# A change to a kernel

A Trainium2 kernel in raw Bass. Each change is traced through the code before it is run; then its result is given, and at the end why.

## The inputs

From the reference program:

~~~python
kernel_name = 'mk_metaformer_d1_conv_nchw128_b10ce7'
~~~

The reference program's inputs, by name, type and shape:

~~~text
x: float32 [2, 128, 64, 64]
L0_conv_b1_offw: float32 [2, 128, 1, 1]
L0_conv_b1_offb: float32 [2]
L0_conv_b1_modw: float32 [1, 128, 1, 1]
L0_conv_b1_modb: float32 [1]
L0_conv_b1_regw: float32 [256, 128, 1, 1]
L0_conv_b1_gng: float32 [256]
L0_conv_b1_gnb: float32 [256]
L0_conv_b2_offw: float32 [2, 128, 1, 1]
L0_conv_b2_offb: float32 [2]
L0_conv_b2_modw: float32 [1, 128, 1, 1]
L0_conv_b2_modb: float32 [1]
L0_conv_b2_regw: float32 [256, 128, 1, 1]
L0_conv_b2_gng: float32 [256]
L0_conv_b2_gnb: float32 [256]
L0_conv_b3_offw: float32 [18, 128, 3, 3]
L0_conv_b3_offb: float32 [18]
L0_conv_b3_modw: float32 [9, 128, 3, 3]
L0_conv_b3_modb: float32 [9]
L0_conv_b3_regw: float32 [256, 128, 3, 3]
L0_conv_b3_gng: float32 [256]
L0_conv_b3_gnb: float32 [256]
L0_conv_b4_offw: float32 [98, 128, 7, 7]
L0_conv_b4_offb: float32 [98]
L0_conv_b4_modw: float32 [49, 128, 7, 7]
L0_conv_b4_modb: float32 [49]
L0_conv_b4_regw: float32 [256, 128, 7, 7]
L0_conv_b4_gng: float32 [256]
L0_conv_b4_gnb: float32 [256]
L0_conv_pool_w: float32 [256, 128, 1, 1]
L0_conv_pool_gng: float32 [256]
L0_conv_pool_gnb: float32 [256]
L0_conv_fuse_w: float32 [128, 1280, 1, 1]
L0_conv_fuse_gng: float32 [128]
L0_conv_fuse_gnb: float32 [128]
L0_ffn_sigma: float32 [16]
L0_ffn_phi: float32 [4096, 16]
L0_ffn_M_u: float32 [4, 3, 128, 128]
L0_ffn_M_phi_plus: float32 [4, 16, 128, 128]
L0_ffn_M_phi_minus: float32 [4, 16, 128, 128]
L0_ffn_log_weights: float32 [4]
L0_ffn_gumbel: float32 [4]
~~~

## The kernel

This version passes the check below. Parts that the changes do not touch are left out, as marked.

~~~python
import concourse.bass as bass
from concourse import mybir
from contextlib import ExitStack
B, C, H, W = 2, 128, 64, 64
HW = H * W
O = 256
TAPS = 49 + 9 + 1 + 1
BRANCHES = ((0, 49), (49, 9), (58, 1), (59, 1))
NBR = len(BRANCHES)
PAD = 3
HP = H + 2 * PAD
TS = H + 3
TROWS = TS * TS
CH = 512
GI = HW // CH
XR = 2 * HP + 28
HR = CH // W + 2 * PAD
NG = B * GI
RING = 6
# ... lines 20 to 22 left out
BS = 64
# ... lines 24 to 27 left out
NFC = 2 * (NBR + 1)
# ... lines 29 to 45 left out
def stage_normalise(nc, x, table, ident, eps6, xsum, xn_dram, w_om, wom):
    ctx = ExitStack()
    with ctx:
# ... lines 49 to 51 left out
        xg = [sb(f"xg{h}", [C, CH]) for h in range(LNB)]
# ... lines 53 to 59 left out
        ps_x = [ctx.enter_context(nc.psum_tensor(f"ps_x{h}", [128, 4, C], F32)) for h in range(LNB)]
        ps_n = [ctx.enter_context(nc.psum_tensor(f"ps_n{h}", [128, CH], F32)) for h in range(LNB)]
# ... lines 62 to 83 left out
        def _(pool):
            for h in range(LNB):
                pool.dma_start(xg[h][:, :], x[0, :, h * CH:h * CH + CH]).then_inc(x_loaded[h], 16)
            pool.memset(zero[:], 0.0).then_inc(zero_set, 1)
            pool.memset(xnpad[:], 0.0).then_inc(pad_zeroed, 1)
            with pool.Fori(1, NK) as k:
                for h in range(LNB):
                    pool.wait_ge(x_turned, k * LNB + h + 1)
                    pool.sem_inc(gate, 1)
                    pool.dma_start(xg[h][:, :], x[bass.ds(k // IK, 1), :, bass.ds((k % IK) * (LNB * CH) + h * CH, CH)]
                                   .rearrange("b c n -> (b c) n")).then_inc(x_loaded[h], 16)
        @block.sync
        def _(sp):
# ... lines 97 to 108 left out
            with sp.Fori(0, B) as b:
                with sp.Fori(0, IK) as i:
                    for h in range(LNB):
                        sp.wait_ge(xn_ready, (b * IK + i) * LNB + h + 1 + LNB)
                        for half in range(2):
                            src = xn[h][64 * half:64 * half + 64, :, :]
                            for slot, (dy, dx) in enumerate(((0, 0), (0, 1), (1, 0), (1, 1))):
                                y0 = b * TS + i * (8 * LNB) + (h * 8 + half + 2 - dy)
                                dst = tab2[bass.ds(y0, 4, step=2), 2 - dx:2 - dx + W, slot * C:(slot + 1) * C]
# ... lines 118 to 131 left out
                    last.then_inc(x_turned, 1)
                for h in range(LNB):
                    pe.wait_ge(xn_ready, k * LNB + h + 1 + LNB)
                    pe.wait_ge(xn_copied, k * LNB + h + 1)
                    for j in range(4):
                        last = nc.tensor.transpose(ps_n[h][:, 128 * j:128 * j + 128], xn[h][:, j, :], ident[:, :])
                    last.then_inc(xn_turned, 1)
        @block.vector
        def _(dve):
            dve.sem_inc(xn_ready, LNB)
            with dve.Fori(0, NK) as k:
                st = Steps(dve, dve_step, k * (2 * LNB))
                for h in range(LNB):
                    dve.wait_ge(x_turned, k * LNB + h + 1 + LNB)
                    for j in range(4):
                        last = nc.vector.bn_stats(stats[h][:, j, :], ps_x[h][:, j, :])
                    st.then(last)
                    dve.sem_inc(gate, 1)
                    for j in range(4):
                        last = nc.vector.bn_aggr(mv[h][:, j, :], stats[h][:, j, :])
                    last.then_inc(var_ready, 1)
                for h in range(LNB):
                    dve.wait_ge(sd_ready, k * LNB + h + 1)
                    st.then(nc.vector.reciprocal(rs[h][:, :], sd[h][:, :]))
                    dve.wait_ge(table_written[h], k * WR + WR)
                    dve.wait_ge(xn_turned, k * LNB + h + 1)
                    for j in range(4):
                        last = nc.vector.tensor_scalar(xn[h][:, j, :], ps_x[h][:, j, :], mv[h][:, j, 0:1],
                                                       rs[h][:, j:j + 1], ALU.subtract, ALU.mult)
                    last.then_inc(xn_ready, 1)
            dve.wait_ge(xn_copied, NG + LNB)
            for b in range(B):
                nc.vector.tensor_reduce(xsum[:, b:b + 1], xnpad[:, b * HP + PAD:b * HP + PAD + H, PAD:PAD + W],
                                        AX.XY, ALU.add)
        @block.scalar
        def _(act):
            act.sem_inc(xn_copied, LNB)
            act.wait_ge(pad_zeroed, 1)
            act.sem_inc(gate, 1)
            with act.Fori(0, B) as b:
                with act.Fori(0, IK) as i:
                    k = b * IK + i
                    for h in range(LNB):
                        act.wait_ge(var_ready, k * LNB + h + 1)
                        nc.scalar.activation(sd[h][:, :], mv[h][:, :, 1], ACT.Sqrt, bias=eps6[:, 0:1])\
                            .then_inc(sd_ready, 1)
                    for h in range(LNB):
                        act.wait_ge(xn_turned, k * LNB + h + 1 + LNB)
                        act.sem_inc(gate, 1)
                        nc.scalar.activation(
                            xnpad[:, bass.ds(b * HP + i * (8 * LNB) + h * 8 + PAD, 8), PAD:PAD + W],
                            ps_n[h][:, :].rearrange("p (y x) -> p y x", x=W), ACT.Copy).then_inc(xn_copied, 1)
            act.wait_ge(xn_copied, NG + LNB)
            act.dma_start(xn_dram, xnpad[:]).then_inc(xn_stored, 16)
            act.wait_ge(xn_stored, 16)
def stage_branches(nc, xn_dram, table, wom, base_om, bias_om, row_off, img_off, regw, ident, y_dram, ystats):
    ctx = ExitStack()
    with ctx:
        sb = lambda name, shape, dt=F32: ctx.enter_context(nc.sbuf_tensor(name, shape, dt))
        sem = lambda name: ctx.enter_context(nc.semaphore(name))
        pair = lambda name: [sem(f"{name}{h}") for h in range(2)]
        base = sb("base", [128, 3, TAPS])
        rowt = sb("rowt", [128, (NG + 1) * 4])
        imgt = sb("imgt", [128, (NG + 1) * 4])
        win = sb("win", [C, 7, HR, W])
        P = sb("P", [128, 3, TAPS])
        sg = sb("sg", [128, TAPS])
        pi = sb("pi", [128, 2, TAPS], I32)
        fl = sb("fl", [128, 2, TAPS])
        gt = sb("gt", [128, 2, TAPS])
        fr = sb("fr", [128, 2, TAPS])
        a = sb("a", [128, 2, TAPS])
        rowf = a[:, 0, :]
        idx_next = sb("idx_next", [128, TAPS, 4], I32)
        wts_next = sb("wts_next", [128, TAPS, 4, 2, 2])
        R = sb("R", [C, TAPS, O])
        idx = sb("idx", [128, TAPS, 4], I32)
        wts = sb("wts", [128, TAPS * 16])
        G = [sb(f"G{s}", [128, 4, 4 * C]) for s in range(RING)]
        acc = [sb(f"acc{h}", [128, 4, C]) for h in range(3)]
# ... lines 212 to 218 stand in the diff
        base_ready = sem("base_ready")
        win_loaded = sem("win_loaded")
        om_done = sem("om_done")
        om_read = sem("om_read")
        mod_ready = sem("mod_ready")
        sig_ready = sem("sig_ready")
        sig_used = sem("sig_used")
        step = sem("om_step")
        offsets_ready = sem("offsets_ready")
        handed = pair("handed")
        r_loaded = sem("r_loaded")
        gathered = [sem(f"gathered{s}") for s in range(RING)]
        first_corner = sem("first_corner")
        corner = sem("corner")
        blended = sem("blended")
        turned = sem("turned")
        copied = sem("copied")
        summed = sem("summed")
        evacuated = sem("evacuated")
        measured = sem("measured")
        stored = [sem(f"y_stored{h}") for h in range(3)]
        gate = sem("c_gate")
        SPLIT = TAPS // 2
        parts = ((0, SPLIT), (SPLIT, TAPS))
        TILE_STEPS = 11
        WINDOW_STEP = 4 * TILE_STEPS + 4
        block = ctx.enter_context(nc.Block())
        ends = [t0 + n for t0, n in BRANCHES]
        centre = 24
        conv_taps = sorted(range(49), key=lambda t: (t != centre, t))
        def columns(t):
            ky, kx = divmod(t, 7)
            if t == centre:
                return TAPS
            return 58 if 2 <= ky <= 4 and 2 <= kx <= 4 else 49
        @block.sync
        def _(sp):
            sp.dma_start(base[:], base_om).then_inc(params, 16)
            sp.dma_start(P[:], bias_om.rearrange("(a k) t -> a k t", a=1).to_broadcast([128, 3, TAPS]))\
                .then_inc(params, 16)
            sp.dma_start(rowt[:], row_off).then_inc(params, 16)
            sp.dma_start(imgt[:], img_off).then_inc(params, 16)
            for h in range(3):
                sp.sem_inc(stored[h], 16)
            def load_window(n, kx):
                row = n * (CH // W) + (n >> 3) * (2 * PAD)
                rows = xn_dram[:, 0:HR, kx:kx + W] if isinstance(n, int) and n == 0 else \
                    xn_dram[:, bass.ds(row, HR), kx:kx + W]
                sp.dma_start(win[:, kx, :, :], rows).then_inc(win_loaded, 16)
            def hand(u):
                lo, hi = parts[u]
                sp.dma_start(idx[:, lo:hi, :], idx_next[:, lo:hi, :]).then_inc(handed[u], 16)
                sp.dma_start(wts[:, 16 * lo:16 * hi], flat(wts_next[:])[:, 16 * lo:16 * hi]).then_inc(handed[u], 16)
            def store(g, br):
                sp.wait_ge(evacuated, g * NBR + (br + 3))
                sp.dma_start(y_dram[bass.ds(g, 1), br, :, :, :].rearrange("g h p n -> (g p) h n"),
                             yb[YB[br]][:, :, :]).then_inc(stored[YB[br]], 16)
            for kx in range(7):
                load_window(0, kx)
            sp.dma_start(R[:], regw).then_inc(r_loaded, 16)
            sp.wait_ge(offsets_ready, 1)
            for u in range(2):
                hand(u)
            for kx in range(7):
                load_window(1, kx)
            with sp.Fori(0, NG) as g:
                sp.wait_ge(offsets_ready, g + 2)
                for u in range(2):
                    sp.wait_ge(blended, g * TAPS + parts[u][1] + RING)
                    hand(u)
                    for kx in range(6) if u == 0 else (6,):
                        if u == 0:
                            sp.wait_ge(blended, g * TAPS + (WINDOW_STEP + 2 * kx + RING))
                        load_window(g + 2, kx)
                        if kx == 3:
                            store(g, 0)
                for br in range(1, NBR):
                    store(g, br)
            for h in range(3):
                sp.wait_ge(stored[h], 16 + 16 * YB.count(h) * NG)
            for h in range(2):
                sp.wait_ge(handed[h], 32 * (NG + 1))
            sp.wait_ge(win_loaded, 7 * 16 * (NG + 2))
        @block.gpsimd
        def _(pool):
            with pool.Fori(0, NG) as g:
                for k in range(TAPS):
                    if k in (0, SPLIT):
                        pool.wait_ge(handed[k // SPLIT], g * 32 + 32)
                        pool.sem_inc(gate, 1)
                    pool.wait_ge(blended, g * TAPS + k + 1)
                    pool.sem_inc(gate, 1)
                    for j in range(4):
                        pool.indirect_dma_start(G[k % RING][:, j, :], None, table,
                                                bass.IndirectOffsetOnAxis(ap=idx[:, k, j:j + 1], axis=0))\
                            .then_inc(gathered[k % RING], 16)
        def groups(eng, body, rows, weights, after):
            for j in range(4):
                rows(0, j)
                weights(0, j)
            eng.sem_inc(gate, 1)
            with eng.Fori(0, NG) as g:
                eng.wait_ge(handed[0], g * 32 + 32)
                eng.sem_inc(gate, 1)
                for lo, hi, tr, tw in ((0, 2, 0, None), (2, 3, None, 0), (3, 4, 1, None), (4, 5, None, 1), (5, 6, 2, None),
                                       (6, 7, None, 2), (7, 8, 3, 3), (8, 9, None, None)):
                    if lo == 5:
# ... lines 326 to 332 stand in the diff
                        weights(g + 1, tw)
# ... lines 334 to 340 stand in the diff
            act.sem_inc(evacuated, 2)
            def rows(n, j):
                m = n * 4 + j
                act.wait_ge(mod_ready, m + 1)
                act.wait_ge(sig_used, m + 1)
                nc.scalar.activation(sg[:, :], P[:, 2, :], ACT.Sigmoid).then_inc(sig_ready, 1)
            def weights(n, j):
                pass
# ... lines 349 to 358 stand in the diff
                n = g * TAPS + q * RING + i
# ... lines 360 to 380 stand in the diff
            dve.sem_inc(blended, RING)
            dve.sem_inc(measured, 2)
            dve.sem_inc(sig_used, 1)
            dve.wait_ge(params, 64)
            nc.vector.tensor_tensor(base[:], base[:], P[:], ALU.add).then_inc(base_ready, 1)
            dve.wait_ge(base_ready, 1)
            ROW_STEPS, WEIGHT_STEPS = 10, 4
            PER = ROW_STEPS + WEIGHT_STEPS
            def rows(n, j):
                m = n * 4 + j
                st = Steps(dve, step, m * PER)
                dve.wait_ge(om_done, m + 1)
                st.then(nc.vector.tensor_tensor(P[:], ps_o[j % 2][:, :, 0:TAPS], base[:], ALU.add))
                dve.sem_inc(om_read, 1)
                dve.sem_inc(mod_ready, 1)
                col = lambda t: t[:, m:m + 1] if isinstance(m, int) else t[:, bass.ds(m, 1)]
                st.then(nc.vector.tensor_scalar(P[:, 0, :], P[:, 0, :], col(rowt), 0.0, ALU.add, ALU.max))
                st.then(nc.vector.tensor_scalar(P[:, 0:2, :], P[:, 0:2, :], 0.0, float(H + 2), ALU.max, ALU.min))
                st.then(nc.vector.tensor_copy(pi[:], P[:, 0:2, :]))
                st.then(nc.vector.tensor_copy(fl[:], pi[:]))
                st.then(nc.vector.tensor_tensor(gt[:], fl[:], P[:, 0:2, :], ALU.is_gt))
                st.then(nc.vector.tensor_tensor(fl[:], fl[:], gt[:], ALU.subtract))
                st.then(nc.vector.tensor_tensor(fr[:], P[:, 0:2, :], fl[:], ALU.subtract))
                st.then(nc.vector.scalar_tensor_tensor(rowf, fl[:, 0, :], float(TS), fl[:, 1, :], ALU.mult, ALU.add))
                if j == 0 and not isinstance(n, int):
                    for u in range(2):
                        dve.wait_ge(handed[u], n * 32)
                st.then(nc.vector.tensor_scalar(idx_next[:, :, j], rowf, col(imgt), None, ALU.add))
                assert st.n == ROW_STEPS
            def weights(n, j):
                m = n * 4 + j
                st = Steps(dve, step, m * PER + ROW_STEPS)
                dve.wait_ge(sig_ready, m + 1)
                st.then(nc.vector.scalar_tensor_tensor(a[:, 1, :], sg[:], 2.0, fr[:, 0, :], ALU.mult, ALU.mult))
                st.then(nc.vector.scalar_tensor_tensor(a[:, 0, :], sg[:], 2.0, a[:, 1, :], ALU.mult, ALU.subtract))
                dve.sem_inc(sig_used, 1)
                for r in range(2):
                    last = nc.vector.tensor_tensor(wts_next[:, :, j, r, 1], a[:, r, :], fr[:, 1, :], ALU.mult)
                st.then(last)
                for r in range(2):
                    last = nc.vector.tensor_tensor(wts_next[:, :, j, r, 0], a[:, r, :], wts_next[:, :, j, r, 1],
                                                   ALU.subtract)
                st.then(last)
# ... lines 424 to 440 stand in the diff
                for br in brs:
                    dve.wait_ge(evacuated, g * NBR + br + 3)
                    dve.sem_inc(gate, 1)
                    for half in range(2):
                        last = nc.vector.bn_stats(ystats[:, 2 * br + half, bass.ds(g * 6, 6)],
                                                  yb[YB[br]][:, half, :])
                    last.then_inc(measured, 1)
            groups(dve, body, rows, weights, after)
            dve.wait_ge(measured, NBR * NG + 2)
        @block.tensor
        def _(pe):
            pe.sem_inc(turned, 3)
            pe.sem_inc(summed, 2)
            pe.sem_inc(om_read, 2)
            def convolve(n, j, lo, hi):
                m = n * 4 + j
                if lo == 0:
                    if j == 0:
                        pe.wait_ge(win_loaded, n * 112 + 112)
                    pe.wait_ge(om_read, m + 1)
                for t in conv_taps[lo:hi]:
                    ky, kx = divmod(t, 7)
                    last = nc.tensor.matmul(ps_o[j % 2][:, :, 0:columns(t)],
                                            win[:, kx, 2 * j + ky:2 * j + ky + 2, :].rearrange("c y x -> c (y x)"),
                                            wom[:, t, :, 0:columns(t)], start=(t == centre), stop=(t == conv_taps[-1]),
                                            skip_group_check=True)
                if hi == 49:
                    last.then_inc(om_done, 1)
            for j in range(4):
                convolve(0, j, 0, 49)
            pe.wait_ge(r_loaded, 16)
            with pe.Fori(0, NG) as g:
                def turn(k):
                    pe.wait_ge(blended, g * TAPS + k + 1 + RING)
                    for j in range(4):
                        last = nc.tensor.transpose(ps_t[k % 2][:, 128 * j:128 * j + 128], acc[k % 3][:, j, :], ident[:, :])
                    last.then_inc(turned, 1)
                def contract(k):
                    br = [k < e for e in ends].index(True)
# ... lines 480 to 488 stand in the diff
                    turn(k)
                    if k:
                        contract(k - 1)
                    j, i = divmod(k, TILE_STEPS)
                    if j < 4 and i:
                        share = lambda i: 49 * i // (TILE_STEPS - 1)
                        convolve(g + 1, j, share(i - 1), share(i))
                contract(TAPS - 1)
def group_affine(dve, act_sem, st, sq, var, sd, a, b, gm, gamma, beta, ready, nc):
    st.then(nc.vector.tensor_tensor(sq, gm[:, 0, :], gm[:, 0, :], ALU.mult))
    st.then(nc.vector.tensor_tensor(var, gm[:, 1, :], sq, ALU.subtract))
    st.then(nc.vector.tensor_scalar(var, var, 0.0, None, ALU.max))
    dve.sem_inc(ready, 1)
    dve.wait_ge(act_sem, 1)
    st.then(nc.vector.reciprocal(sd, sd))
    st.then(nc.vector.tensor_tensor(a, gamma, sd, ALU.mult))
    st.then(nc.vector.tensor_tensor(b, gm[:, 0, :], a, ALU.mult))
    st.then(nc.vector.tensor_tensor(b, beta, b, ALU.subtract))
def stage_fuse(nc, y_dram, ystats, xsum, pool_w, fuse_w, gnp, gnf, blk16, blk8, eps5, fu, fa, fb):
    ctx = ExitStack()
    with ctx:
        sb = lambda name, shape, dt=F32: ctx.enter_context(nc.sbuf_tensor(name, shape, dt))
        sem = lambda name: ctx.enter_context(nc.semaphore(name))
        pw = sb("pw", [C, O])
        fw = sb("fw", [128, NFC, C])
        gp = sb("gp", [128, 2, B, NFC])
        gf = sb("gf", [C, 2, B])
        mv = sb("mv", [128, B, 2 * NBR, 2])
        me = sb("me", [128, 2, B * NFC])
        gm = sb("gm", [128, 2, B * NFC])
        sq = sb("sq", [128, B * NFC])
        var = sb("var", [128, B * NFC])
        sd = sb("sd", [128, B * NFC])
        ya = sb("ya", [128, B * NFC])
        ybb = sb("ybb", [128, B * NFC])
        xmean = sb("xmean", [C, B])
        y5 = sb("y5", [128, B, 2])
        z5 = sb("z5", [128, 2, B])
        bias5 = sb("bias5", [C, B])
        YR = 4
        yin = [sb(f"yin{h}", [128, 2 * NBR, CH]) for h in range(YR)]
        fstats = sb("fstats", [C, NG * 6])
        fmv = sb("fmv", [C, B, 2])
        fme = sb("fme", [C, 2, B])
        fgm = sb("fgm", [C, 2, B])
        fsq = sb("fsq", [C, B])
        fvar = sb("fvar", [C, B])
        fsd = sb("fsd", [C, B])
        ps_s = ctx.enter_context(nc.psum_tensor("ps_s", [128, 2, 64], F32))
        ps_f = [ctx.enter_context(nc.psum_tensor(f"ps_f{h}", [C, CH], F32)) for h in range(YR)]
        params = sem("f_params")
        step = sem("f_step")
        xm_ready = sem("xm_ready")
        y5_ready = sem("y5_ready")
        me_ready = sem("me_ready")
        gm_ready = sem("gm_ready")
        var_ready = sem("f_var_ready")
        sd_ready = sem("f_sd_ready")
        ab_ready = sem("ab_ready")
        z5_ready = sem("z5_ready")
        b5_summed = sem("b5_summed")
        b5_ready = sem("b5_ready")
        y_loaded = [sem(f"y_loaded{h}") for h in range(YR)]
        z_ready = sem("z_ready")
        fused = sem("fused")
        fu_ready = sem("fu_ready")
        fu_measured = sem("fu_measured")
        fme_ready = sem("fme_ready")
        fgm_ready = sem("fgm_ready")
        fvar_ready = sem("fvar_ready")
        fsd_ready = sem("fsd_ready")
        gate = sem("f_gate")
        block = ctx.enter_context(nc.Block())
        view = lambda t: t.rearrange("p (b n) -> p b n", b=B)
        @block.sync
        def _(sp):
            sp.dma_start(pw[:], pool_w).then_inc(params, 16)
            sp.dma_start(fw[:], fuse_w).then_inc(params, 16)
            sp.dma_start(gp[:], gnp).then_inc(params, 16)
            sp.dma_start(gf[:], gnf).then_inc(params, 16)
            with sp.Fori(0, NG // YR) as i:
                for h in range(YR):
                    sp.wait_ge(fused, i * YR + h + 1)
                    sp.dma_start(yin[h][:], y_dram[bass.ds(i * YR + h, 1), :, :, :, :]
                                 .rearrange("g b h p n -> (g p) (b h) n")).then_inc(y_loaded[h], 16)
        @block.tensor
        def _(pe):
# ... lines 576 to 578 left out
            for half in range(2):
                last = nc.tensor.matmul(ps_s[:, half, 0:B], pw[:, 128 * half:128 * half + 128], xmean[:, :],
# ... lines 581 to 586 left out
            for half in range(2):
                last = nc.tensor.matmul(ps_s[:, 1, 0:B], fw[:, 2 * NBR + half, :], z5[:, half, :],
                                        start=(half == 0), stop=(half == 1))
            last.then_inc(b5_summed, 1)
            with pe.Fori(0, NG // YR) as i:
                for h in range(YR):
                    pe.wait_ge(z_ready, i * YR + h + 1)
                    pe.wait_ge(fu_ready, i * YR + h + 1)
                    for n in range(2 * NBR):
                        last = nc.tensor.matmul(ps_f[h][:, :], fw[:, n, :], yin[h][:, n, :],
                                                start=(n == 0), stop=(n == 2 * NBR - 1))
# ... lines 598 to 601 left out
        def _(act):
# ... lines 603 to 608 left out
            with act.Fori(0, B) as b:
                with act.Fori(0, GI // YR) as i:
                    k = b * (GI // YR) + i
                    def copy_out(h):
                        act.wait_ge(fused, k * YR + h + 1 + YR)
                        act.sem_inc(gate, 1)
                        nc.scalar.activation(fu[:, bass.ds(b * HW + i * (YR * CH) + h * CH, CH)], ps_f[h][:, :],
                                             ACT.Identity, bias=bias5[:, bass.ds(b, 1)]).then_inc(fu_ready, 1)
                    for h in range(YR):
                        act.wait_ge(y_loaded[h], k * 16 + 16)
                        act.sem_inc(gate, 1)
                        for n in range(2 * NBR):
                            last = nc.scalar.activation(yin[h][:, n, :], yin[h][:, n, :], ACT.Relu,
                                                        bias=ybb[:, bass.ds(b * NFC + n, 1)],
                                                        scale=ya[:, bass.ds(b * NFC + n, 1)])
# ... lines 624 to 630 left out
        def _(dve):
            st = Steps(dve, step)
            nc.vector.tensor_scalar(xmean[:], xsum[:], 1.0 / HW, None, ALU.mult).then_inc(xm_ready, 1)
            for b in range(B):
                for n in range(2 * NBR):
                    last = nc.vector.bn_aggr(mv[:, b, n, :], ystats[:, n, b * GI * 6:(b + 1) * GI * 6])
            st.then(last)
            m0, m1 = view(me[:, 0, :])[:, :, 0:2 * NBR], view(me[:, 1, :])[:, :, 0:2 * NBR]
# ... lines 639 to 643 left out
            nc.vector.tensor_copy(view(me[:, 0, :])[:, :, 2 * NBR:], y5[:])
            nc.vector.tensor_tensor(view(me[:, 1, :])[:, :, 2 * NBR:], y5[:], y5[:], ALU.mult).then_inc(me_ready, 1)
# ... lines 646 to 652 left out
            st.then(nc.vector.tensor_tensor(z5v, y5[:], view(ya[:])[:, :, 2 * NBR:], ALU.mult))
            st.then(nc.vector.tensor_tensor(z5v, z5v, view(ybb[:])[:, :, 2 * NBR:], ALU.add))
# ... lines 655 to 657 left out
            with dve.Fori(0, NG // YR) as i:
                for h in range(YR):
                    dve.wait_ge(fu_ready, i * YR + h + 1 + YR)
                    dve.sem_inc(gate, 1)
                    nc.vector.bn_stats(fstats[:, bass.ds(i * (6 * YR) + h * 6, 6)],
                                       fu[:, bass.ds(i * (YR * CH) + h * CH, CH)]).then_inc(fu_measured, 1)
# ... lines 664 to 674 left out
def stage_sum(nc, x, fu, fa, fb, accum):
    ctx = ExitStack()
    with ctx:
        sb = lambda name, shape, dt=F32: ctx.enter_context(nc.sbuf_tensor(name, shape, dt))
        sem = lambda name: ctx.enter_context(nc.semaphore(name))
        xg = [sb(f"t_xg{h}", [C, CH]) for h in range(2)]
        rb = [sb(f"t_rb{h}", [C, CH]) for h in range(2)]
# ... lines 682 to 689 left out
        def _(sp):
            with sp.Fori(0, B) as b:
                with sp.Fori(0, NH) as i:
                    for h in range(2):
                        sp.wait_ge(t_added[h], b * NH + i + 1)
                        sp.dma_start(xg[h][:, :], x[bass.ds(b, 1), :, bass.ds(i * (2 * CH) + h * CH, CH)]
                                     .rearrange("b c n -> (b c) n")).then_inc(x_loaded[h], 16)
        @block.scalar
        def _(act):
            with act.Fori(0, B) as b:
                with act.Fori(0, NH) as i:
                    for h in range(2):
                        act.wait_ge(t_added[h], b * NH + i + 1)
                        act.sem_inc(gate, 1)
                        nc.scalar.activation(rb[h][:, :], fu[:, bass.ds(b * HW + i * (2 * CH) + h * CH, CH)], ACT.Relu,
                                             bias=fb[:, bass.ds(b, 1)], scale=fa[:, bass.ds(b, 1)])\
                            .then_inc(relu_ready[h], 1)
        @block.vector
        def _(dve):
            for h in range(2):
                dve.sem_inc(t_added[h], 1)
            with dve.Fori(0, B) as b:
                with dve.Fori(0, NH) as i:
                    for h in range(2):
# ... lines 714 to 717 left out
                        nc.vector.tensor_tensor(
                            accum[:, bass.ds(b * 2, 2), bass.ds(i * CH + h * (CH // 2), CH // 2)],
                            parity(rb[h]), parity(xg[h]), ALU.add).then_inc(t_added[h], 1)
def stage_tokens(nc, ident, eps5, accum, uT, dft, dft_edge, spec_dram):
    ctx = ExitStack()
    with ctx:
# ... lines 724 to 734 left out
        ps_x = [ctx.enter_context(nc.psum_tensor(f"ps_tx{h}", [128, 4, C], F32)) for h in range(2)]
        ps_n = ctx.enter_context(nc.psum_tensor("ps_tn", [C, CH], F32))
        ps_d = [ctx.enter_context(nc.psum_tensor(f"ps_td{h}", [C, 2, CH], F32)) for h in range(2)]
        ps_e = ctx.enter_context(nc.psum_tensor("ps_te", [C, 2 * NF], F32))
# ... lines 739 to 755 left out
        blocks = lambda bp: accum[:, bass.ds(bp, 1), :].rearrange("c o (n s) -> c (o n) s", s=BS)
# ... lines 757 to 768 left out
        def _(pool):
            pool.memset(uT[:, :, 0:1], 0.0).then_inc(edge_zeroed, 1)
            with pool.Fori(0, 2 * B) as bp:
                with pool.Fori(0, 2) as i:
                    for h in range(2):
                        pool.wait_ge(t_turned[h], bp * 2 + i + 1)
                        pool.sem_inc(gate, 1)
                        nc.gpsimd.tensor_copy(tch[h][:, :].rearrange("c (s n) -> c n s", n=NB),
                                              blocks(bp)[:, :, bass.ds(i * 32 + h * 16, 16)]).then_inc(t_copied[h], 1)
        @block.scalar
        def _(act):
# ... lines 780 to 787 left out
            def copy_out(k):
                b, p, i = k // 4, (k // 2) % 2, k % 2
                for h in range(2):
                    act.wait_ge(u_turned, k * 2 + (h + 2))
                    act.sem_inc(gate, 1)
                    nc.scalar.activation(
                        uT[:, bass.ds(b * 2 + p, 1), 1:1 + HALF].rearrange("c o (n s) -> c (o n) s", s=BS)
                        [:, :, bass.ds(i * 32 + h * 16, 16)],
                        ps_n[:, :].rearrange("c (s n) -> c n s", n=NB), ACT.Copy).then_inc(uT_ready, 1)
                    act.wait_ge(transformed[h], k + 2)
                    act.sem_inc(gate, 1)
                    half = lambda lo, n: spec[:, :, bass.ds(b, 1), bass.ds(p, 1), :, bass.ds(lo, n)]\
                        .rearrange("d f b q r s -> d s r (f b q)")
                    for q in range(2):
                        last = nc.scalar.activation(
                            half((1 - i) * 32 + (16 - 16 * h + 8 * q), 8),
                            ps_d[h][:, q, :].rearrange("d (s r f) -> d s r f", r=2, f=NF), ACT.Copy)
                    if h == 1:
                        last = nc.scalar.activation(
                            spec[:, :, bass.ds(b, 1), bass.ds(p, 1), :, BS:EX].rearrange("d f b q r s -> d (r s) (f b q)"),
                            ps_e[:, :].rearrange("d (r f) -> d r f", r=2), ACT.Copy)
# ... lines 809 to 876 left out
def stage_mixtures(nc, phi, dft_taps, m_phi, m_u, sigma, logw, gumbel, accum, uT, mh, ml, hot, kern_dram):
    ctx = ExitStack()
    with ctx:
# ... lines 880 to 895 left out
        ps_m = [ctx.enter_context(nc.psum_tensor(f"ps_m{q}", [C, CH], F32)) for q in range(2)]
        ps_k = [ctx.enter_context(nc.psum_tensor(f"ps_k{q}", [128, CH], F32)) for q in range(2)]
# ... lines 898 to 919 left out
        NK = 2 * KF * 2 * BS // CH
        @block.sync
        def _(sp):
            sp.dma_start(taps_dft[:], dft_taps).then_inc(phi_loaded, 16)
            sp.dma_start(windows[:], bass.AP(tensor=phi.tensor, offset=0, ap=[[BS, NB], [PADC, 2 * KF], [1, 2 * BS]]))\
# ... lines 925 to 939 left out
        def _(act):
# ... lines 941 to 946 left out
            for n in range(NK):
                act.wait_ge(k_done, n + 1)
                nc.scalar.activation(flat(kern[:])[:, n * CH:(n + 1) * CH], ps_k[n % 2][:, :], ACT.Copy).then_inc(k_copied, 1)
            act.wait_ge(sig_rooted, 2)
            for k in range(KF):
                c, n = divmod(k, KC)
                act.wait_ge(mt_ready, c + 1)
                nc.scalar.activation(mh[:, :, k, :], mt[c % 2][:, :, n, :], ACT.Copy, scale=sg[:, k:k + 1])\
                    .then_inc(m_rounded, 1)
        @block.vector
        def _(dve):
# ... lines 958 to 984 left out
            def add_regions(hi):
                nonlocal n
                while n < hi:
                    b, p, r = regions[n]
                    dve.wait_ge(mixed, n + 1)
                    acc = accum[:, 2 * b + p, CH * r:CH * r + CH]
                    nc.vector.tensor_tensor(acc, acc, ps_m[n % 2][:, :], ALU.add).then_inc(added, 1)
# ... lines 992 to 1012 left out
        def _(pe):
            pe.wait_ge(phi_loaded, 32)
            for n in range(NK):
                if n >= 2:
                    pe.wait_ge(k_copied, n - 1)
                nc.tensor.matmul(ps_k[n % 2][:, :], taps_dft[:, :], flat(windows[:])[:, n * CH:(n + 1) * CH],
                                 start=True, stop=True).then_inc(k_done, 1)
            pe.wait_ge(mus_ready, 1)
            for n, (b, p, r) in enumerate(regions):
                pe.wait_ge(added, n + 1)
                for s, (lo, hi, seg) in enumerate(segments(r)):
                    for lag in range(3):
                        q, shift = (p - lag) % 2, (p - lag) // 2
                        c0 = 1 + CH * r + lo + shift
                        last = nc.tensor.matmul(ps_m[n % 2][:, lo:hi], mus[:, lag, seg, :], uT[:, 2 * b + q, c0:c0 + hi - lo],
                                                start=(s == 0 and lag == 0), stop=(lag == 2), skip_group_check=True)
                last.then_inc(mixed, 1)
def stage_spectral(nc, spec_dram, kern_dram, y2_dram, mh, ml):
    ctx = ExitStack()
    with ctx:
# ... lines 1033 to 1044 left out
        yo = [sb(f"yo{h}", [128, CH]) for h in range(2)]
        BANKS = 4
        ps_p = [ctx.enter_context(nc.psum_tensor(f"ps_p{q}", [128, KC, C], F32)) for q in range(BANKS)]
        ps_y = [ctx.enter_context(nc.psum_tensor(f"ps_yf{q}", [128, CH], F32)) for q in range(2)]
# ... lines 1049 to 1069 left out
        def _(sp):
            for h in range(2):
                sp.sem_inc(y_stored[h], 16)
            with sp.Fori(0, NF // 2) as i:
                for h in range(2):
                    f = i * 2 + h
                    sp.wait_ge(t_split, f + 1)
                    sp.dma_start(u0[h][:].rearrange("d b q r s -> d (b q r s)"),
                                 spec_dram[bass.ds(f, 1), :, :].rearrange("f d n -> (f d) n")).then_inc(u_loaded[h], 16)
                    for g in range(2):
                        for c in range(2):
                            src = bass.AP(tensor=kern_dram.tensor, offset=(2 * g + c) * NF * 2 * KF * 2 * BS + 1,
                                          ap=[[2 * KF * 2 * BS, NF], [1, BS], [2 * BS, 2 * KF], [1, BS]])
                            sp.dma_start(t0[BS * g:BS * g + BS, :, BS * c:BS * c + BS],
                                         src[bass.ds(f, 1), :, :, :].rearrange("f s k r -> (f s) k r")).then_inc(t_loaded, 16)
# ... lines 1085 to 1111 left out
        def _(act):
            act.sem_inc(y_copied, 2)
            with act.Fori(0, NF // 2) as i:
                for h in range(2):
                    f = i * 2 + h
                    for kc in range(NC):
# ... lines 1118 to 1120 left out
                        for n, (q, b) in enumerate(tiles):
                            act.wait_ge(p_mixed, c * TILES + n + 1)
                            nc.scalar.activation(dest(ph[kc % 2], q, b), ps_p[n % BANKS][:, :, :], ACT.Copy)\
# ... lines 1124 to 1127 left out
                    nc.scalar.activation(yo[h][:, :], ps_y[h][:, :], ACT.Copy).then_inc(y_copied, 1)
                    act.wait_ge(y_copied, f + 3)
                    act.dma_start(y2_dram[bass.ds(f, 1), :, :].rearrange("f p n -> (f p) n"), yo[h][:, :])\
# ... lines 1131 to 1143 left out
        def _(pe):
# ... lines 1145 to 1149 left out
            with pe.Fori(0, NF // 2) as i:
# ... lines 1151 to 1158 left out
                def convolve(h, kc):
# ... lines 1160 to 1163 left out
                    for k in range(KC):
                        x = [t[kc % 2][:, k, :, :, :].rearrange("p q b e -> p (q b e)") for t in (ph, pl)]
                        w = [t[h][:, 2 * (KC * (kc // 2) + k) + kc % 2, :] for t in (th, tl)]
                        last = product(ps_y[h][:, :], *w, *x, kc == 0 and k == 0, kc == NC - 1 and k == KC - 1)
# ... lines 1168 to 1176 left out
def stage_output(nc, y2_dram, idft, hot, accum, out):
    ctx = ExitStack()
    with ctx:
# ... lines 1180 to 1183 left out
        RC = 16
        yd = [sb(f"yd{h}", [128, RC // 2, CH]) for h in range(2)]
        ob = [sb(f"ob{h}", [C, CH]) for h in range(2)]
        ps_i = [ctx.enter_context(nc.psum_tensor(f"ps_i{q}", [C, RC, NB], F32)) for q in range(2)]
# ... lines 1188 to 1200 left out
        def _(sp):
# ... lines 1202 to 1210 left out
            for n in range(NG):
                b, g = divmod(n, GI)
                sp.wait_ge(o_ready[n % 2], n // 2 + 1)
                sp.dma_start(out[b, :, g * CH:(g + 1) * CH], ob[n % 2][:, :]).then_inc(o_stored[n % 2], 16)
# ... lines 1215 to 1217 left out
        def _(dve):
# ... lines 1219 to 1222 left out
            for i in range(SEG):
                n = NB >> i
                for r in range(2):
                    half = slice(64 * r, 64 * r + 64)
                    ins = nc.vector.scalar_tensor_tensor(reach[half, r, 0:n], inv[half, 0:n], hot[half, i:i + 1],
                                                         reach[half, r, 0:n], ALU.mult, ALU.add)
# ... lines 1229 to 1233 left out
            for c in range(parts):
                for p in range(2):
                    for b in range(B):
                        dve.wait_ge(inverted, n + 1)
                        acc = accum[:, 2 * b + p, :].rearrange("e (n s) -> e n s", s=BS)[:, :, RC * c:RC * c + RC]
                        nc.vector.tensor_tensor(acc, acc, ps_i[n % 2][:].rearrange("e s n -> e n s"), ALU.add)\
# ... lines 1240 to 1242 left out
            for n in range(NG):
# ... lines 1244 to 1246 left out
                nc.vector.tensor_copy(ob[n % 2][:, :].rearrange("p (n a) -> p a n", a=2),
                                      accum[:, 2 * b:2 * b + 2, g * (CH // 2):(g + 1) * (CH // 2)]).then_inc(o_ready[n % 2], 1)
# ... lines 1249 to 1263 left out
def program(nc, d):
    ctx = ExitStack()
    with ctx:
# ... lines 1267 to 1271 left out
        y2_dram = nc.dram_tensor("y2_dram", (NF, 128, CH), F32, kind="Internal").ap()
        y_dram = nc.dram_tensor("y_dram", (NG, NBR, 2, 128, CH), F32, kind="Internal").ap()
# ... lines 1274 to 1279 left out
        ystats = sb("ystats", [128, 2 * NBR, NG * 6])
# ... lines 1281 to 1293 left out
        with nc.sbuf_tensor("wom", [C, 49, 3, TAPS], F32) as wom:
# ... lines 1295 to 1311 left out
def kernel(**inputs):
# ... lines 1313 to 1320 left out
    w_om = np.zeros((C, 7, 7, 3, TAPS), f)
    bias_om = np.zeros((3, TAPS), f)
    base = np.zeros((128, 3, TAPS), f)
    regw = np.zeros((C, TAPS, O), f)
    p = np.arange(128)
    t0 = 0
    for name, k in (("b4", 7), ("b3", 3), ("b1", 1), ("b2", 1)):
        n, lo = k * k, (7 - k) // 2
        offw = g[P + name + "_offw"].reshape(n, 2, C, k, k)
        w_om[:, lo:lo + k, lo:lo + k, 0:2, t0:t0 + n] = offw.transpose(2, 3, 4, 1, 0)
        w_om[:, lo:lo + k, lo:lo + k, 2, t0:t0 + n] = g[P + name + "_modw"].transpose(1, 2, 3, 0)
# ... lines 1332 to 1338 left out
    a["w_om"] = w_om.reshape(C, 49, 3, TAPS)
# ... lines 1340 to 1388 left out
~~~

## The check

Each version is built for the chip and then run in the instruction-level simulator with its race detector on. The run must end, and the outputs must be finite and agree with the reference within bounds. A version can fail by a data race, a semaphore race, a deadlock, NaN or inf, wrong values, a read of memory that it has not written, or a refusal by the build. The simulator fills memory that was never written with NaN and refuses most reads of bytes that still belong to an earlier tile.

## Change 1, to the kernel above

~~~diff
--- before.py
+++ after.py
@@ -212,7 +212,8 @@
         sT = [sb(f"sT{h}", [C, CH]) for h in range(2)]
         yb = [sb(f"yb{h}", [128, 2, CH]) for h in range(3)]
         YB = (0, 1, 0, 2)
-        ps_y = [ctx.enter_context(nc.psum_tensor(f"ps_y{h}", [128, 2, CH], F32)) for h in range(2)]
+        ps_y = ctx.enter_context(nc.psum_tensor("ps_y", [128, 2, CH], F32))
+        ps_a = [ctx.enter_context(nc.psum_tensor(f"ps_a{h}", [128, 4, C], F32)) for h in range(2)]
         ps_t = [ctx.enter_context(nc.psum_tensor(f"ps_t{h}", [C, CH], F32)) for h in range(2)]
         ps_o = [ctx.enter_context(nc.psum_tensor(f"ps_o{h}", [128, 3, 128], F32)) for h in range(2)]
         params = sem("om_params")
@@ -326,7 +327,7 @@
                         eng.wait_ge(handed[1], g * 32 + 32)
                         eng.sem_inc(gate, 1)
                     with eng.Fori(lo, hi) as q:
-                        body(g, q)
+                        body(g, q, lo == 8)
                     if tr is not None:
                         rows(g + 1, tr)
                     if tw is not None:
@@ -334,7 +335,7 @@
                     eng.sem_inc(gate, 1)
                 after(g, (0,))
                 with eng.Fori(9, 10) as q:
-                    body(g, q)
+                    body(g, q, False)
                 after(g, (1, 2, 3))
         @block.scalar
         def _(act):
@@ -349,10 +350,10 @@
             def corner0(g, q, i):
                 n = g * TAPS + q * RING + i
                 act.wait_ge(gathered[i], (g * (TAPS // RING) + q) * 64 + 64)
-                act.wait_ge(turned, n + 1)
+                act.wait_ge(blended, n + (RING - 1))
                 act.sem_inc(gate, 1)
                 for j in range(4):
-                    last = nc.scalar.activation(acc[i % 3][:, j, :], G[i][:, j, 0:C], ACT.Copy,
+                    last = nc.scalar.activation(ps_a[i % 2][:, j, :], G[i][:, j, 0:C], ACT.Copy,
                                                 scale=wts[:, bass.ds(q * (16 * RING) + (i * 16 + j * 4), 1)])
                 last.then_inc(first_corner, 1)
             def copy_out(g, q, i):
@@ -360,21 +361,26 @@
                 act.wait_ge(turned, n + 4)
                 act.wait_ge(summed, n + 1)
                 nc.scalar.activation(sT[i % 2][:, :], ps_t[i % 2][:, :], ACT.Copy).then_inc(copied, 1)
-            def body(g, q):
+            def body(g, q, b4_ends):
                 corner0(g, q, 0)
                 for i in range(1, RING):
                     corner0(g, q, i)
                     copy_out(g, q, i - 1)
+                    if b4_ends and i == 1:
+                        evacuate(g, 0)
                 copy_out(g, q, RING - 1)
+            def evacuate(g, br):
+                act.wait_ge(summed, g * TAPS + ends[br] + 2)
+                n = YB.count(YB[br])
+                act.wait_ge(stored[YB[br]], g * (16 * n) + 16 * (YB[:br].count(YB[br]) + 1))
+                act.wait_ge(measured, g * NBR + br + 1)
+                for half in range(2):
+                    last = nc.scalar.activation(yb[YB[br]][:, half, :], ps_y[:, half, :], ACT.Copy)
+                last.then_inc(evacuated, 1)
             def after(g, brs):
                 for br in brs:
-                    act.wait_ge(summed, g * TAPS + ends[br] + 2)
-                    n = YB.count(YB[br])
-                    act.wait_ge(stored[YB[br]], g * (16 * n) + 16 * (YB[:br].count(YB[br]) + 1))
-                    act.wait_ge(measured, g * NBR + br + 1)
-                    for half in range(2):
-                        last = nc.scalar.activation(yb[YB[br]][:, half, :], ps_y[br % 2][:, half, :], ACT.Copy)
-                    last.then_inc(evacuated, 1)
+                    if br:
+                        evacuate(g, br)
             groups(act, body, rows, weights, after)
         @block.vector
         def _(dve):
@@ -424,17 +430,19 @@
                 assert st.n == WEIGHT_STEPS
                 if j == 3:
                     dve.sem_inc(offsets_ready, 1)
-            def body(g, q):
+            def body(g, q, b4_ends):
                 for i in range(RING):
                     n = g * TAPS + q * RING + i
                     dve.wait_ge(first_corner, n + 1)
                     for c in range(1, 4):
                         if c > 1:
                             dve.wait_ge(corner, n * 2 + c - 1)
+                        if c == 3:
+                            dve.wait_ge(turned, n + 1)
                         for j in range(4):
                             last = nc.vector.scalar_tensor_tensor(
-                                acc[i % 3][:, j, :], G[i][:, j, c * C:(c + 1) * C],
-                                wts[:, bass.ds(q * (16 * RING) + (i * 16 + j * 4 + c), 1)], acc[i % 3][:, j, :],
+                                (acc[i % 3] if c == 3 else ps_a[i % 2])[:, j, :], G[i][:, j, c * C:(c + 1) * C],
+                                wts[:, bass.ds(q * (16 * RING) + (i * 16 + j * 4 + c), 1)], ps_a[i % 2][:, j, :],
                                 ALU.mult, ALU.add)
                         last.then_inc(corner if c < 3 else blended, 1)
             def after(g, brs):
@@ -480,9 +488,9 @@
                     t0, n = BRANCHES[br]
                     pe.wait_ge(copied, g * TAPS + k + 1)
                     if k == t0:
-                        pe.wait_ge(evacuated, g * NBR + br + 1)
+                        pe.wait_ge(evacuated, g * NBR + br + 2)
                     for half in range(2):
-                        last = nc.tensor.matmul(ps_y[br % 2][:, half, :], R[:, k, 128 * half:128 * half + 128],
+                        last = nc.tensor.matmul(ps_y[:, half, :], R[:, k, 128 * half:128 * half + 128],
                                                 sT[k % 2][:, :], start=(k == t0), stop=(k == ends[br] - 1))
                     last.then_inc(summed, 1)
                 for k in range(TAPS):
~~~

### Trace

1. Hunks in the diff's order.
 - Allocation: two-slot `ps_y` becomes one `[128, 2, CH]`, and `ps_a[0..1]`, `[128, 4, C]` F32, is new.
 - `groups`: `body` gains a flag, `lo == 8` in the list and `False` for q = 9.
 - Scalar `corner0`: waits on `blended` at n + 5 instead of `turned`, and writes `ps_a[i % 2]` instead of `acc[i % 3]`.
 - Scalar `body`/`evacuate`/`after`: branch 0 is evacuated inside q = 8 after `copy_out(g, q, 0)`; `after` skips branch 0.
 - Vector `body`: corners 1 and 2 work in `ps_a`; corner 3 reads `ps_a` and writes `acc[i % 3]` behind `turned`.
 - Tensor `contract`: the `evacuated` threshold rises by one and the output is the single `ps_y`.

2. PSUM space. `ps_y` takes 2·512·4 = 4096 B, or 2 banks. `ps_a` takes 4·128·4 = 2048 B each, 2 banks. `ps_t` takes 2 banks. `ps_o` takes 1536 B each. The two removed banks equal the two added, so `ps_o` still begins after six full banks, as before. Each half of `ps_y`, each `ps_a` and each `ps_t` is exactly one bank. The total fits eight.

3. Operand legality. `corner0` writes fp32 to PSUM from ScalarE. The blend takes `G` from SBUF as one tensor input, `ps_a` as the other, and an SBUF pointer scalar. The Trainium skill's PSUM page allows VectorE one PSUM tensor input and demands 4-byte writes; one input and F32 satisfy both. All operands start at partition 0.

4. Can ScalarE overwrite a `ps_a` bank that VectorE still uses? `blended` starts at 6, so `act.wait_ge(blended, n + (RING - 1))` means n − 1 completed taps, that is taps 0 to n − 2. TAPS = 60 is a multiple of RING, so i % 2 equals n % 2 across groups. Tap 0 needs 5 and tap 1 needs 6; both hold once VectorE has made its initial increment. Tap 2 needs 7, tap 0 blended; tap 0 was the previous user of bank 0. Tap 60 (g = 1, i = 0) needs 65: 59 completed, taps 0 to 58, and tap 58 used bank 0. The last tap of the stage follows the same arithmetic. The increment rides on corner 3's j = 3 instruction, the last reader of the bank, in a strict FIFO. So the write waits for the reads.

5. Bank conflict between ScalarE and VectorE. While VectorE works on tap n, ScalarE can only be writing tap n + 1, as tap n + 2 needs tap n blended. Those are opposite banks. VectorE enters tap n's bank only after `dve.wait_ge(first_corner, n + 1)`, raised by ScalarE's last j. No simultaneous access remains.

6. Read-after-write inside VectorE. Corner 2 waits for `corner` 2n + 1 and corner 3 for 2n + 2; corners 1 and 2 supply exactly two increments per tap. Each is attached to the last of four instructions, so the in-place chain in `ps_a` is closed. The first contents of `ps_a` come from `corner0`, so nothing unwritten is read.

7. Does `acc[i % 3]` get overwritten before its transpose? Its writer is now only VectorE's corner 3, behind `dve.wait_ge(turned, n + 1)`. `turned` starts at 3, so this means n − 2 turns, taps 0 to n − 3. The earlier user of the slot is n − 3. Tap 0 passes at 1; tap 3 needs 4, turn 0; tap 59 needs 60, turn 56. TensorE reads tap k after `blended` k + 1 + RING, which is now the only write of that slot. Ordered both ways.

8. What lost cover when ScalarE's `turned` wait moved? `sT` and `ps_t` are guarded by `copy_out`'s own `turned` and `summed` waits. `G` reuse hangs on `blended`, which still follows ScalarE's read through `first_corner`. The window reload waits for 48 blended taps: blend 47 needs `turned` 48, turn 44, and the last convolution share is issued at k = 43 ahead of it in TensorE's program order. The convolution reads are still behind it.

9. Steady-state cycle check. `corner0(n + 1)` needs blend n − 1; `copy_out(n)` needs turn n and contracts through n − 2. Blend n needs turn n − 3, which follows contract n − 5, which needs copy n − 5. All of these lie earlier on ScalarE's queue. There is no circular wait here.

10. Single `ps_y` at the branch 0 to 1 border. At q = 8, ScalarE runs corner0(48), corner0(49), copy_out(48), evacuate(g, 0). The evacuation waits `summed` ≥ 60g + 51, 49 contracts, through tap 48. TensorE reaches contract(48) after turn(49), which needs blend 49; corner0(49) has already been issued. Contract(48) needs copy 48, also earlier. The evacuation therefore proceeds without corner0(50). Contract(49) waits `evacuated` ≥ 4g + 3; with the initial 2 that is exactly branch 0 evacuated. Had the evacuation remained after q = 8, copy_out(51) would have needed contract 49; the move removes that suspicion.

11. Later borders. In q = 9, copy_out(59) needs turn 59 and contracts through 57; turn 59 precedes contract(58) on TensorE, so the body ends. evacuate(1) needs 58 contracts, available. It releases contract(58), whose threshold is 4g + 4. evacuate(2) needs 59 contracts and releases contract(59) at 4g + 5. evacuate(3) needs all 60. The next group's contract(0) waits 4(g + 1) + 2, all four evacuated. Each threshold matches the single buffer, both for overwrite safety and for progress.

12. `yb` and its waits. evacuate(g, 0) needs `stored[0]` ≥ 32g + 16, 2g stores, and `measured` ≥ 4g + 1, that is 4g − 1 measurements: branch 2 of group g − 1, done in VectorE's previous `after`. At g = 0 both are met by initial counts (16 and 2). evacuate(g, 2) needs branch 0 stored and measured; the sync queue stores it at kx = 3 after 54 blended taps, and VectorE measures it in `after(g, (0,))` before q = 9. The moved block waits on nothing later than itself.

13. Names and flags. `evacuate` is defined before `groups` calls `body`. `Fori(8, 9)` makes one trip, so one evacuation per group. VectorE's `body` accepts the third argument. `start` still opens each branch on each half's own bank, after the prior branch was read. `blended` and `turned` have one incrementing engine each, so the new waits are met by one sequence of increments.

14. Weighing. No fault was found in the printed lines. The riskiest new access is ScalarE writing `ps_a[i % 2]` next to VectorE's reads; `act.wait_ge(blended, n + (RING - 1))` closes it. The riskiest wait, contract(49) on the single `ps_y`, is served by `if b4_ends and i == 1`. The arithmetic order of the four corners is unchanged, so values should agree. The version is expected to pass.

Verdict before the run: it passes the check (chance of passing: 91 in 100).

### Result

The version passed the check. It also gave the right result on a Trainium2 chip.

## Why change 1 passed

A near version deadlocked:

~~~text
DeadlockException: Deadlock detected!
simulate(): machine quiescent with 17 timeline(s) still parked — deadlock:
  Core 0: ACT waits for PE, PE waits for ACT.
  The program has branches, so an instruction said to be still to come may never run.
  Core 0: ACT is stuck at I-2846 (EventSemaphore, just before kernel.py:363): turned (Sem144) is 54 and must be >= 55. PE I-5609 (Matmult, kernel.py:479) adds 1 on each pass of its loop, and PE is stuck in that loop at I-6345; 59 more instructions would add to it.
[cut]
~~~

From that version to this one (the hunks that bear on the fault; 2 others are left out):

~~~diff
--- before.py
+++ after.py
@@ -328,5 +328,5 @@
                         eng.sem_inc(gate, 1)
                     with eng.Fori(lo, hi) as q:
-                        body(g, q)
+                        body(g, q, lo == 8)
                     if tr is not None:
                         rows(g + 1, tr)
@@ -362,19 +362,24 @@
                 act.wait_ge(summed, n + 1)
                 nc.scalar.activation(sT[i % 2][:, :], ps_t[i % 2][:, :], ACT.Copy).then_inc(copied, 1)
-            def body(g, q):
+            def body(g, q, b4_ends):
                 corner0(g, q, 0)
                 for i in range(1, RING):
                     corner0(g, q, i)
                     copy_out(g, q, i - 1)
+                    if b4_ends and i == 1:
+                        evacuate(g, 0)
                 copy_out(g, q, RING - 1)
+            def evacuate(g, br):
+                act.wait_ge(summed, g * TAPS + ends[br] + 2)
+                n = YB.count(YB[br])
+                act.wait_ge(stored[YB[br]], g * (16 * n) + 16 * (YB[:br].count(YB[br]) + 1))
+                act.wait_ge(measured, g * NBR + br + 1)
+                for half in range(2):
+                    last = nc.scalar.activation(yb[YB[br]][:, half, :], ps_y[:, half, :], ACT.Copy)
+                last.then_inc(evacuated, 1)
             def after(g, brs):
                 for br in brs:
-                    act.wait_ge(summed, g * TAPS + ends[br] + 2)
-                    n = YB.count(YB[br])
-                    act.wait_ge(stored[YB[br]], g * (16 * n) + 16 * (YB[:br].count(YB[br]) + 1))
-                    act.wait_ge(measured, g * NBR + br + 1)
-                    for half in range(2):
-                        last = nc.scalar.activation(yb[YB[br]][:, half, :], ps_y[:, half, :], ACT.Copy)
-                    last.then_inc(evacuated, 1)
+                    if br:
+                        evacuate(g, br)
             groups(act, body, rows, weights, after)
         @block.vector
~~~

The easiest place to break was the border between branches 0 and 1, because all four branches now share the one `ps_y`. `contract(49)` waits `evacuated` at `g * NBR + br + 2`, which is 4g + 3. `evacuated` starts at 2, so branch 0 must be evacuated first.

`if b4_ends and i == 1` places `evacuate(g, 0)` right after `copy_out(g, q, 0)` at q = 8, which is tap 48. It waits `summed` ≥ 60g + 51, that is contracts 0 to 48. Everything these need from ScalarE lies earlier on its queue.

The near version kept this evacuation in `after`, behind all of q = 8. Its message has `turned` at 54, needing 55. `turned` starts at 3, so turns 0 to 50 are done, and `act.wait_ge(turned, n + 4)` gives n = 51. TensorE runs `turn(50)` and then `contract(49)`, so turn 51 sits behind that contract. The message does not print TensorE's own wait at I-6345, but it says that PE waits for ACT. Copies 49 and 50 come before ScalarE's stuck wait, so of TensorE's waits ahead of turn 51 only `contract(49)`'s `evacuated` ≥ 3 still depends on ScalarE. ScalarE waited for turn 51 and TensorE for an evacuation queued behind that wait.

The deciding rule comes from the code: an engine's queue cannot pass a wait to reach the increment that would release it.

The trace in hindsight. The forecast was right. Step 10 decided it: the evacuation waits only for contracts through tap 48, and `contract(49)` needs exactly that evacuation. Its remark that with the old placement "copy_out(51) would have needed contract 49" is the near version's deadlock: 55 − 4 = 51. The pass settles, for the simulator, the doubts about `ps_a` bank sharing in steps 4 and 5 and about the later borders in step 11. On the chip one correct result is reported, which does not prove every schedule. No step rested on left-out lines.

To carry over. When a double-buffered accumulator becomes a single one, find the first write that now waits for the evacuation, then check that the evacuating engine reaches it before any wait that depends on that write.
